# Weight abs-mean loads moved to the ScalarE DMA queue with their own semaphores, and the abs, quantisation and second-half x-normalisation schedules re-spread

A Trainium2 kernel in raw Bass for eight cores, reviewed for correctness before it was run.

## The reference

~~~python
import numpy as np
import jax
import jax.numpy as jnp
def _softmax(x, axis=-1):
    return jax.nn.softmax(x, axis=axis)
def _gelu(x):
    return jax.nn.gelu(x, approximate=True)
def _silu(x):
    return jax.nn.silu(x)
def _sigmoid(x):
    return jax.nn.sigmoid(x)
def _layernorm(x, axis=-1, eps=1e-5):
    m = jnp.mean(x, axis=axis, keepdims=True)
    v = jnp.var(x, axis=axis, keepdims=True)
    return (x - m) / jnp.sqrt(v + eps)
def _scatter_add(tgt, idx, src, axis=0):
    return tgt.at[idx].add(src)
def _segment_sum(src, seg, n):
    return jax.ops.segment_sum(src, seg, n)
kernel_name = 'mk_recurrent_d1_jaxref_2048_cbf732'
def setup_inputs(seed: int = 0):
    np.random.seed(seed)
    _w = jnp.asarray
    def _L0_attn_setup():
        import jax, jax.numpy as jnp
        import numpy as np
        D_MODEL = 2048
        NHEAD = 16
        LN_EPS = 1e-05
        key = jax.random.key(seed)
        ks = jax.random.split(key, 6)
        scale = 1.0 / np.sqrt(D_MODEL)
        return {'x': jax.random.normal(ks[0], (4, 4096, D_MODEL), dtype=jnp.float32), 'Wq': jax.random.normal(ks[1], (D_MODEL, D_MODEL), dtype=jnp.float32) * scale, 'Wv': jax.random.normal(ks[2], (D_MODEL, D_MODEL), dtype=jnp.float32) * scale, 'Wg': jax.random.normal(ks[3], (D_MODEL, D_MODEL), dtype=jnp.float32) * scale, 'Wo': jax.random.normal(ks[4], (D_MODEL, D_MODEL), dtype=jnp.float32) * scale, 'beta': jnp.full((NHEAD,), -0.2, dtype=jnp.float32), 'ln_g': jnp.ones((D_MODEL,), dtype=jnp.float32), 'ln_b': jnp.zeros((D_MODEL,), dtype=jnp.float32)}
    _L0_attn_in = _L0_attn_setup()
    def _L0_ffn_setup():
        import jax, jax.numpy as jnp
        import numpy as np
        DIM = 2048
        INNER = 4 * DIM
        EPS = 1e-05
        def simple_rms_norm(x):
            d = x.shape[-1]
            n = jnp.linalg.norm(x, axis=-1, keepdims=True)
            return x / jnp.maximum(n, 1e-12) * jnp.sqrt(jnp.asarray(d, x.dtype))
        def activation_quant(x):
            scale = 127.0 / jnp.clip(jnp.max(jnp.abs(x), axis=-1, keepdims=True), EPS)
            return jnp.clip(jnp.round(x * scale), -128, 127) / scale
        def weight_quant(w):
            scale = 1.0 / jnp.clip(jnp.mean(jnp.abs(w)), EPS)
            return jnp.clip(jnp.round(w * scale), -1, 1) / scale
        def ste(x, q):
            return x + jax.lax.stop_gradient(q - x)
        def bitlinear158(x, w):
            xn = simple_rms_norm(x)
            xq = ste(xn, activation_quant(xn))
            wq = ste(w, weight_quant(w))
            return jnp.einsum('bsi,oi->bso', xq, wq)
        key = jax.random.key(seed)
        k1, k2, k3 = jax.random.split(key, 3)
        x = jax.random.normal(k1, (4, 2048, DIM), dtype=jnp.float32)
        w1 = jax.random.normal(k2, (INNER, DIM), dtype=jnp.float32) * DIM ** (-0.5)
        w2 = jax.random.normal(k3, (DIM, INNER), dtype=jnp.float32) * INNER ** (-0.5)
        return {'x': x, 'w1': w1, 'w2': w2}
    _L0_ffn_in = _L0_ffn_setup()
    _d = {
        "L0_attn_x": _L0_attn_in["x"],
        "L0_attn_Wq": _L0_attn_in["Wq"],
        "L0_attn_Wv": _L0_attn_in["Wv"],
        "L0_attn_Wg": _L0_attn_in["Wg"],
        "L0_attn_Wo": _L0_attn_in["Wo"],
        "L0_attn_beta": _L0_attn_in["beta"],
        "L0_attn_ln_g": _L0_attn_in["ln_g"],
        "L0_attn_ln_b": _L0_attn_in["ln_b"],
        "L0_ffn_w1": _L0_ffn_in["w1"],
        "L0_ffn_w2": _L0_ffn_in["w2"],
    }
    _x0 = _d["L0_attn_x"]
    _d["L0_attn_x"] = jax.random.normal(jax.random.fold_in(jax.random.key(seed), 1), (2, 16384, 2048), dtype=_x0.dtype)
    del _x0
    return _d
def reference(L0_attn_x, L0_attn_Wq, L0_attn_Wv, L0_attn_Wg, L0_attn_Wo, L0_attn_beta, L0_attn_ln_g, L0_attn_ln_b, L0_ffn_w1, L0_ffn_w2):
    def _L0_attn_ref(x, Wq, Wv, Wg, Wo, beta, ln_g, ln_b):
        import jax, jax.numpy as jnp
        import numpy as np
        D_MODEL = 2048
        NHEAD = 16
        LN_EPS = 1e-05
        B, S, D = x.shape
        H = NHEAD
        Dh = D // H
        q = (x @ Wq).reshape(B, S, H, Dh)
        v = (x @ Wv).reshape(B, S, H, Dh)
        lam = jax.nn.sigmoid(beta)[None, :, None]
        v_t = jnp.moveaxis(v, 1, 0)
        def step(prev, vt):
            new = lam * prev + vt
            return (new, new)
        _, rest = jax.lax.scan(step, v_t[0], v_t[1:])
        states = jnp.concatenate([v_t[:1], rest], axis=0)
        states = jnp.moveaxis(states, 0, 1)
        y = (q * states).reshape(B, S, D)
        mu = jnp.mean(y, axis=-1, keepdims=True)
        var = jnp.var(y, axis=-1, keepdims=True)
        y = (y - mu) * jax.lax.rsqrt(var + LN_EPS) * ln_g + ln_b
        gate = jax.nn.silu(x @ Wg)
        y = y * gate
        return y @ Wo
    def _L0_ffn_ref(x, w1, w2):
        import jax, jax.numpy as jnp
        import numpy as np
        DIM = 2048
        INNER = 4 * DIM
        EPS = 1e-05
        def simple_rms_norm(x):
            d = x.shape[-1]
            n = jnp.linalg.norm(x, axis=-1, keepdims=True)
            return x / jnp.maximum(n, 1e-12) * jnp.sqrt(jnp.asarray(d, x.dtype))
        def activation_quant(x):
            scale = 127.0 / jnp.clip(jnp.max(jnp.abs(x), axis=-1, keepdims=True), EPS)
            return jnp.clip(jnp.round(x * scale), -128, 127) / scale
        def weight_quant(w):
            scale = 1.0 / jnp.clip(jnp.mean(jnp.abs(w)), EPS)
            return jnp.clip(jnp.round(w * scale), -1, 1) / scale
        def ste(x, q):
            return x + jax.lax.stop_gradient(q - x)
        def bitlinear158(x, w):
            xn = simple_rms_norm(x)
            xq = ste(xn, activation_quant(xn))
            wq = ste(w, weight_quant(w))
            return jnp.einsum('bsi,oi->bso', xq, wq)
        h = jax.nn.gelu(bitlinear158(x, w1), approximate=False)
        h = jax.nn.gelu(h, approximate=False)
        return bitlinear158(h, w2)
    x = L0_attn_x
    xn = _layernorm(x, axis=-1)
    s = _L0_attn_ref(xn, L0_attn_Wq, L0_attn_Wv, L0_attn_Wg, L0_attn_Wo, L0_attn_beta, L0_attn_ln_g, L0_attn_ln_b)
    g = _silu(_L0_ffn_ref(xn, L0_ffn_w1, L0_ffn_w2))
    x = x + s * g
    return x
~~~

## The kernel before

This version passed the check below.

Parts that the change does not touch are left out, as marked.

~~~python
import numpy as np
import ml_dtypes
import concourse.bass as bass
import concourse.mybir as mybir
from concourse.bass_utils import run_bass_kernel_spmd
from contextlib import ExitStack
F32 = mybir.dt.float32
BF16 = mybir.dt.bfloat16
FP8 = mybir.dt.float8e4
I32 = mybir.dt.int32
AF = mybir.ActivationFunctionType
ALU = mybir.AluOpType
AX = mybir.AxisListType
D = 2048
INNER = 8192
NCORE = 8
TOK = 4096
PREF = 12288
NPT = PREF // 128
NT = 512
LN_EPS = 1e-5
SQD = 45.254833995939045
SQI = 90.50966799187809
Q, GV, GG, GO = 0, 1, 2, 3
ABS_SHARE = {0: 24, 1: 90, 2: 100, 3: 42}
QUANT_SHARE = {0: 36, 1: 20, 2: 20, 3: 32, 4: 20}
EARLY = 8
NE = EARLY // 2
SPLIT = 5
EARLY_AT = (0, 4, 10)
HR = 64 + EARLY
class Tally:
    def __init__(self, sem, table):
        self.sem, self.n, self.table = sem, 0, table
    def up(self, *name, k=1):
        self.n += k
        if name:
            self.table[name] = self.n
        return k
    def mark(self, *name):
        self.table[name] = self.n
    def at(self, *name):
        return self.table.get(name, 1)
def share(total, s, steps=64):
    return range(total * s // steps, total * (s + 1) // steps)
ABS_BASE = {0: 0, 1: 24, 2: 114, 3: 214}
QUANT_BASE = {0: 0, 1: 36, 2: 56, 3: 76, 4: 108}
def abs_share(st, s):
    if st == 0:
        return [ABS_BASE[0] + g for g in share(ABS_SHARE[0], s - 48, 16)] if s >= 48 else []
    return [ABS_BASE[st] + g for g in share(ABS_SHARE[st], s)]
PREF_HOME = [0, 1, 2, 3, 0, 1, 2, 3, 0, 1, 2, 4, 0, 1, 2, 4, 0, 1, 4, 0, 1, 4, 0, 1]
def slot_step(k):
    return 16 + (k - 12) * 30 // 12
def slot_at(s):
    return [k for k in range(12, 25) if slot_step(k) == s]
def home_before(g):
    old = [i for i in range(g) if PREF_HOME[i] == PREF_HOME[g]]
    return old[-1] if old else -1
def o0_step(i):
    return 5 + i * 58 // 63
def o0_chunks(s):
    return [divmod(i + 64, 16) for i in range(64) if o0_step(i) == s]
def quant_steps(st, s):
    if st == Q:
        return share(QUANT_SHARE[Q], s, 56) if s < 56 else []
    return share(QUANT_SHARE[st], s)
def ring_attn(hf, st, c):
    return 64 * hf + 16 * st + c
def ring_up(b, k):
    if b == 0:
        return 128 + k
    if k >= NE:
        return 192 + 88 * (b - 1) + k
    return 160 + k if b == 1 else 224 + 88 * (b - 2) + k
def ring_down(b, r):
    if b == 0:
        return 160 + NE + r
    return 224 + 88 * (b - 1) + (NE if b < 7 else 0) + r
PASSES = ("M2", "M5", "M4", "M3", "M1", "M6", "M7")
COMBO = {"M2": 0, "M5": 1, "M1": 2, "M6": 3, "M7": 4}
T_PAIR = {2: ((1, 0), (0, 0), -1), 3: ((0, 1), (1, 1), -1), 4: ((0, 0), (1, 1), 1),
          5: ((0, 0), (0, 1), 1), 6: ((1, 0), (1, 1), 1)}
W_PAIR = ((2, 3, 1), (0, 1, 1), (0, 3, 1), (2, 0, -1), (1, 3, -1))
QUADRANT = ((1, 0), (0, 1), (1, 1), (0, 0))
# ... lines 86 to 90 left out
QUADS = ((0,), (1, 2), (3, 4), (5,))
# ... lines 92 to 112 left out
def _program(nc, tables):
    def dt(name, shape, dtyp, kind):
        return nc.dram_tensor(name, shape, dtyp, kind=kind).ap()
# ... lines 116 to 132 left out
    with ExitStack() as ctx:
# ... lines 134 to 137 left out
        OX, OY, ORING, OZ = 0, 65536, 131072, 147456
        OXT, OROW, OMACC, OBG, OQST, OP, OSM = 163840, 172032, 176128, 178176, 194560, 198656, 206848
# ... lines 140 to 149 left out
        macc = [at("macc0", 512, F32, OMACC), at("macc1", 512, F32, OP + 4096)]
        bg = [at(f"bg{i}", 1024, F32, OBG + 4096 * i) for i in range(4)]
        bgi = [at(f"bgi{i}", 1024, I32, OBG + 4096 * i) for i in range(4)]
        pf = [[at(f"pf{h}{j}", 2048, BF16, home + 4096 * j) for j in range(4)]
# ... lines 154 to 205 left out
        MEAN = small("MEAN", 32)
        VAR = small("VAR", 32)
        RS = small("RS", 32)
        AQ = small("AQ", 32)
# ... lines 210 to 220 left out
        ptm = small("ptm", 4)
        expc = [small(f"expc{i}", 64) for i in range(2)]
        BASE = [small(f"BASE{i}", 64, BF16) for i in range(2)]
        zsum = small("zsum", 8)
        cons = small("cons", 2)
        wcol = small("wcol", 8)
        fh = small("fh", 32)
        assert OSM + spot[0] <= 212800, spot[0]
        ps = [ctx.enter_context(nc.psum_tensor(f"ps{i}", [128, 512], F32)) for i in range(8)]
        def tally(name):
            return Tally(ctx.enter_context(nc.semaphore(name)), tables.setdefault(name, {}))
        T = tally("t_done")
        V = tally("v_done")
        S = tally("s_done")
        CL = tally("consts_loaded")
        XS = [tally(f"x_loaded{i}") for i in range(4)]
        XT = [tally(f"xt_loaded{i}") for i in range(4)]
        XP = [tally(f"xq_loaded{i}") for i in range(4)]
        P = tally("p_done")
        PF = [[tally(f"pref_loaded{h}{j}") for j in range(4)] for h in range(5)]
        BG = [tally(f"bg_loaded{i}") for i in range(4)]
        RG = [tally(f"ring_loaded{i}") for i in range(4)]
        RF = [tally(f"wq_loaded{i}") for i in range(4)]
        QS = [tally(f"quant_stored{i}") for i in range(2)]
        SS = [tally(f"s_stored{i}") for i in range(2)]
        XR = [tally(f"res_loaded{i}") for i in range(4)]
        SI = [tally(f"s_loaded{i}") for i in range(4)]
        OS = [tally(f"out_stored{i}") for i in range(4)]
        CI = [tally(f"quad_loaded{i}") for i in range(4)]
        CS = [tally(f"combo_stored{i}") for i in range(4)]
        def xn_at(c, n):
            return xn[:, 2048 * c + 512 * n:2048 * c + 512 * n + 512]
        def y_at(c, n):
            return y[:, 2048 * c + 512 * n:2048 * c + 512 * n + 512]
        def tok(t, n):
            return t[:, 512 * n:512 * n + 512]
        def h_at(b, ic):
            i = (64 * b + ic) % HR
            return y[:, 512 * i:512 * i + 512] if i < 64 else hx[:, 512 * (i - 64):512 * (i - 64) + 512]
        def up_bank(blk, ic):
            return ic % 4 if ic >= EARLY and blk < 2 else 4 + ic % 4
# ... lines 262 to 269 left out
        def e2_half(th):
            return e2b[:, 256 * th:256 * th + 256].rearrange("p (o t) -> p o t", o=1).broadcast_to([128, 2, 256])
        def bg_src(g):
            i, hh = g // 2, g % 2
            if i < 64:
# ... lines 275 to 288 left out
        def sync(b):
            def load_x(n, m):
                i = 4 * n + m
                if n == 4 and m < 2:
                    b.wait_ge(V.sem, V.at("yg", 0, 63))
                elif i >= 4:
                    b.wait_ge(V.sem, V.at("xst", i - 4 if i < 6 else i - 2))
                r = 512 * n + 128 * m
                k = xs_at(i)
                b.dma_start(out=xs[k][:, :], in_=x_d[r:r + 128, :]).then_inc(XS[k].sem, XS[k].up("x", i, k=16))
            def load_xt(n, c):
                i = 16 * n + c
                if i >= 4:
                    b.wait_ge(P.sem, P.at("xn", i - 4))
                    b.wait_ge(S.sem, S.at("xsq", i - 4))
                b.dma_start(out=xt[i % 4][:, :], in_=xT_d[n, c]).then_inc(XT[i % 4].sem, XT[i % 4].up("xt", i, k=16))
            def load_xq(blk, c):
                i = 128 + 16 * blk + c
                if i < 132:
                    b.wait_ge(P.sem, P.at("xn", i - 4))
                else:
                    b.wait_ge(V.sem, V.at("xqi", i - 4))
                b.wait_ge(S.sem, S.at("xq", i - 4) if i >= 132 else S.at("xsq", i - 4))
                b.dma_start(out=xt[i % 4][:, :], in_=xT_d[blk, c]).then_inc(XT[i % 4].sem, XT[i % 4].up("xt", i, k=16))
            def load_bg(g, k):
                if g < 4:
                    b.wait_ge(T.sem, T.at("pz", 22))
                elif g < 260:
                    b.wait_ge(S.sem, S.at("abs", g - 4))
                else:
                    b.wait_ge(V.sem, V.at("qf", g - 4))
                b.dma_start(out=bg[g % 4][:, :], in_=bg_src(k)).then_inc(BG[g % 4].sem, BG[g % 4].up("bg", g, k=16))
            def store_quant(j):
                b.wait_ge(V.sem, V.at("quant", j))
                b.dma_start(out=quant_dst(j), in_=qst[j % 2][:, :]).then_inc(QS[j % 2].sem, QS[j % 2].up("q", j, k=16))
            def load_pair(j):
                if j >= 2:
                    store_quant(j - 2)
                for hh in range(2):
                    load_bg(256 + 2 * j + hh, 2 * j + hh)
            for m in range(4):
                load_x(0, m)
            for dst, src in ((ident, ident_i), (iota, iota_i), (beta, beta_i), (lng, lng_i), (lnb, lnb_i)):
                b.dma_start(out=dst[:, :], in_=src).then_inc(CL.sem, CL.up(k=16))
            b.dma_start(out=id16[0:16, :], in_=id16_i).then_inc(CL.sem, CL.up("all", k=16))
            for n in range(4):
                for c in range(16):
                    load_xt(n, c)
                    if n < 3 and c in (1, 2, 5, 8):
                        load_x(n + 1, (1, 2, 5, 8).index(c))
            for s in range(48, 64):
                for g in abs_share(0, s):
                    load_bg(g, g)
            for st in (GV, GG, GO):
                for s in range(64):
                    for g in abs_share(st, s):
                        load_bg(g, g)
                    if st == GO:
                        if s < 4:
                            load_x(4, s)
                            load_xt(4, s)
                        for n, c in o0_chunks(s):
                            if (n, c) < (7, 12):
                                load_xt(n + (c + 4) // 16, (c + 4) % 16)
                            if n < 7 and c in (1, 2, 5, 8):
                                load_x(n + 1, (1, 2, 5, 8).index(c))
            for st in range(4):
                for s in range(64):
                    for j in quant_steps(st, s):
                        load_pair(QUANT_BASE[st] + j)
                    if st == GO and s % 2 == 1:
                        load_xq(s // 32, (s // 2) % 16)
            b.wait_ge(QS[0].sem, QS[0].at("q", 62))
            b.wait_ge(QS[1].sem, QS[1].at("q", 63))
            def load_ring(r, src):
                b.wait_ge(T.sem, T.at("blk", r - 4))
                b.dma_start(out=wf[r % 4][:, :], in_=src).then_inc(RF[r % 4].sem, RF[r % 4].up("w", r, k=16))
            for blk in range(8):
                for k in range(0 if blk == 0 else NE, 32):
                    load_ring(ring_up(blk, k), wq1_d[k])
                    if blk == 0 and k >= 3:
                        for j in share(QUANT_SHARE[4], k - 3, 32):
                            load_pair(QUANT_BASE[4] + j)
                if blk == 0:
                    for k in range(29, 32):
                        for j in share(QUANT_SHARE[4], k, 32):
                            load_pair(QUANT_BASE[4] + j)
                    store_quant(126)
                    store_quant(127)
                if blk < 7:
                    for k in range(NE):
                        load_ring(ring_up(blk + 1, k), wq1_d[k])
                if blk == 0:
                    for i in range(2):
                        b.wait_ge(QS[i].sem, QS[i].at("q", 126 + i))
                if blk == 0:
                    for r in range(32):
                        load_ring(ring_down(0, r), wq2_d[r])
                for r in range(56 if blk else 0):
                    m, qd = PASSES[r // 8], r % 8
                    if m in COMBO:
                        if blk == 1:
                            i = (5 * qd + COMBO[m]) % 4
                            b.wait_ge(CS[i].sem, CS[i].at("c", qd, COMBO[m]))
                        load_ring(ring_down(blk, r), wqs_d[COMBO[m], qd])
                    else:
                        load_ring(ring_down(blk, r), wq2_d[quad_tile(qd, 3 if m == "M4" else 0)])
            for i in range(4):
                b.wait_ge(OS[i].sem, OS[i].at("o", 7, 12 + i))
        def pool(b):
# ... lines 399 to 403 left out
            def load_pref(g):
                old = home_before(g)
                if old >= 0:
                    b.wait_ge(T.sem, T.at("pz", old))
                elif PREF_HOME[g] == 4:
                    b.wait_ge(V.sem, V.at("xst", 15))
                for i in range(4 * g, 4 * g + 4):
                    t, sem = pref(i)
                    b.dma_start(out=t[:, :], in_=xp_d[128 * i:128 * i + 128, :]).then_inc(sem.sem, sem.up("p", i, k=16))
            def x_norm(n, c):
                i = 16 * n + c
                b.wait_ge(V.sem, V.at("xc", i))
                if n >= 4 and c == 0:
                    b.wait_ge(T.sem, T.at("mm", 0, GG, 60 + n - 4))
                b.tensor_tensor(xn_at(c, n % 4), xt[i % 4][:, :], rsb[:, :], ALU.mult).then_inc(P.sem, P.up("xn", i))
            def add_sum(hf, s):
# ... lines 420 to 451 left out
            for r in range(16, 19):
                load_w(0, GV, r - 16)
            for k in range(16, 128):
                if k + 3 < 128:
                    load_w((k + 3) // 64, (k + 3) // 16 % 4, (k + 3) % 16)
                hf, st, c = k // 64, k // 16 % 4, k % 16
                if st == GV:
                    for s in range(4 * c, 4 * c + 4):
                        add_sum(hf, s)
                        if c > 0:
                            add_square(hf, s)
                if st == GO:
                    if hf == 0:
                        for s in range(4 * c, 4 * c + 4):
                            for xnn, xc in o0_chunks(s):
                                x_norm(xnn, xc)
                    b.wait_ge(S.sem, S.at("ev", hf, GO, 4 * c + 3))
                    b.dma_start(out=s_d[hf, c], in_=sst[c % 2][:, :]
                                ).then_inc(SS[c % 2].sem, SS[c % 2].up("s", hf, c, k=16))
# ... lines 471 to 561 left out
        def vector(b):
# ... lines 563 to 685 left out
            def pref_part(k, q):
                if q == 0:
                    if k > 0:
                        pref_var(k - 1)
                    if k < 24:
                        pref_expc(k)
                elif q == 1:
                    if k > 0:
                        pref_bias(k - 1)
                    if k < 24:
                        pref_stats(k, 0)
                elif q == 3 and k < 24:
                    pref_stats(k, 1)
            def q_rows(blk, banks):
# ... lines 700 to 703 left out
            def q_chunk(blk, c):
                i = 128 + 16 * blk + c
                X = XT[i % 4] if blk < 2 else XP[i % 4]
# ... lines 707 to 749 left out
            def quant_pair(j):
# ... lines 751 to 757 left out
                V.mark("quant", j)
            def quant_share(st, s, n=64):
                for j in (quant_steps(st, s) if n == 64 else share(QUANT_SHARE[st], s, n)):
                    quant_pair(QUANT_BASE[st] + j)
            for hf in range(2):
                if hf == 1:
                    b.wait_ge(S.sem, S.at("abs", 255))
                    own()
                    b.reduce_sum(wcol[:, 0:1], absw[:, 0:128], AX.X).then_inc(V.sem, V.up())
# ... lines 767 to 773 left out
                    for s in range(64):
                        if s == 0:
                            x_final(7, 5)
                            own()
                            b.tensor_scalar(E1[:, :], E1[:, :], wcol[:, 2:3], None, ALU.mult).then_inc(V.sem, V.up("e1"))
                        quant_share(Q, s)
                for s, (c, n) in enumerate(steps(hf, GV)):
                    if hf == 0 and n == 0:
                        b.wait_ge(T.sem, T.at("carry", c))
                        own()
                        b.tensor_copy(carry[:, c:c + 1], ps[4][:, c:c + 1]).then_inc(V.sem, V.up("carry", c))
                    b.wait_ge(T.sem, T.at("mm", hf, GV, s))
                    b.wait_ge(S.sem, S.at("ev", hf, Q, 63))
                    if hf == 1 and s < 2:
# ... lines 788 to 796 left out
                    if hf == 1:
                        quant_share(GV, s)
                for n in range(4):
                    b.wait_ge(T.sem, T.at("ymean", hf, n))
# ... lines 801 to 813 left out
                def gated(s):
                    c1, n1 = divmod(s, 4)
                    b.wait_ge(S.sem, S.at("ev", hf, GG, s))
                    b.wait_ge(V.sem, V.at("nrm2", hf, s))
                    b.scalar_tensor_tensor(y_at(c1, n1), nrmt[s % 2][:, :], lnb[:, c1:c1 + 1], gate[s % 4][:, :],
                                           ALU.add, ALU.mult).then_inc(V.sem, V.up("yg", hf, s))
                for s, (c, n) in enumerate(steps(hf, GG)):
                    own()
                    b.tensor_tensor(nrmt[s % 2][:, :], y_at(c, n), tok(sumy, n), ALU.subtract
# ... lines 823 to 830 left out
                    if hf == 1:
                        quant_share(GG, s)
                gated(63)
                for s in range(64):
# ... lines 835 to 845 left out
                    else:
                        if s in (3, 36):
                            q_rows(s // 32, (5, 6, 7))
                        if s % 2 == 1 and s > 3:
                            k = (s - 5) // 2
                            q_chunk(k // 16, k % 16)
                        quant_share(GO, s)
            for k in (30, 31):
                q_chunk(1, k % 16)
# ... lines 855 to 863 left out
            def up_stats(blk, ic):
# ... lines 865 to 873 left out
                if blk > 0 and ic == 0:
                    b.tensor_copy(hsum[p][:, :], hsq[i % 2][:, :]).then_inc(V.sem, V.up("acc", blk, ic))
                elif blk > 0:
                    b.tensor_tensor(hsum[p][:, :], hsum[p][:, :], hsq[i % 2][:, :], ALU.add
                                    ).then_inc(V.sem, V.up("acc", blk, ic))
# ... lines 879 to 888 left out
            def combo(qd, piece):
# ... lines 890 to 896 left out
                if q == 0:
                    if 5 * qd + i >= 4:
                        b.wait_ge(CS[k].sem, CS[k].at("c", (5 * qd + i - 4) // 5, (5 * qd + i - 4) % 5))
                    elif qd + i == 0:
                        for h in range(2):
                            b.wait_ge(QS[h].sem, QS[h].at("q", 126 + h))
# ... lines 903 to 971 left out
                t_ops(blk, 5, 0, 16)
                b.wait_ge(T.sem, T.at("pass", blk, 4))
                for i in range(4):
                    b.tensor_tensor(part(d, i), part(d, i), ps[i][:, :], ALU.add).then_inc(V.sem, V.up())
                    b.tensor_tensor(part(c11, i), part(c11, i), ps[i][:, :], ALU.add).then_inc(V.sem, V.up("m1", blk))
                t_ops(blk, 5, 16, 32)
                t_ops(blk, 6, 0, 16)
                b.wait_ge(T.sem, T.at("pass", blk, 5))
                for i in range(4):
                    out_unit(blk, 8 + i, ps[4 + i][:, :], part(d, i))
                t_ops(blk, 6, 16, 32)
                b.wait_ge(T.sem, T.at("pass", blk, 6))
                for i in range(4):
                    out_unit(blk, 12 + i, ps[i][:, :], part(c11, i))
                V.mark("c11", blk)
            for blk in range(8):
                for ic in range(EARLY if blk else 0, 64):
                    up_scale(blk, ic)
                    if ic >= (EARLY + 2 if blk else 2):
                        up_stats(blk, ic - 2)
                    if blk == 0 and ic % 2 == 1:
                        quant_share(4, ic // 2, 32)
                    if blk == 1:
                        qd, pieces = combo_at(ic)
                        for piece in pieces:
                            combo(qd, piece)
                    if 1 <= blk < 7:
                        if ic == q_row_step(blk) + 1:
                            q_rows(blk + 1, (4, 5, 6) if blk == 1 else (0, 1, 2))
                        for k in range(16):
                            if q_step(blk, k) == ic:
                                q_chunk(blk + 1, k)
                up_stats(blk, 62)
                up_stats(blk, 63)
                if blk < 7:
                    up_scale(blk + 1, 0)
                    up_scale(blk + 1, 1)
                b.wait_ge(T.sem, T.at("hfin", blk))
                own()
                b.reduce_max(fh[:, 0:4], ps[0][:, :].rearrange("p (m f) -> p m f", m=4), AX.X).then_inc(V.sem, V.up())
                b.tensor_copy(fh[:, 4:8], ps[1][:, 0:4]).then_inc(V.sem, V.up())
                own()
# ... lines 1014 to 1060 left out
        def scalar(b):
# ... lines 1062 to 1107 left out
            def pref_part(k, q):
                if q == 0 and k > 0:
                    pref_ln(k - 1)
                elif q == 1 and k > 0:
                    pref_base(k - 1)
                if k < 24:
                    pref_pass(k, q)
            def evac(hf, st, s, c, n, bank):
                b.wait_ge(T.sem, T.at("mm", hf, st, s))
                if st == Q:
                    if hf == 1 and s == 0:
                        b.wait_ge(T.sem, T.at("mm", 0, GO, 63))
                    b.activation(y_at(c, n), ps[bank][:, :], AF.Copy).then_inc(S.sem, S.up("ev", hf, st, s))
                elif st == GG:
                    if s >= 4:
                        b.wait_ge(V.sem, V.at("yg", hf, s - 4))
                    elif s == 0:
                        b.wait_ge(V.sem, V.at("kept", hf, 15))
                    b.activation(gate[s % 4][:, :], ps[bank][:, :], AF.Silu).then_inc(S.sem, S.up("ev", hf, st, s))
                else:
                    if n == 0 and c >= 2:
                        b.wait_ge(SS[c % 2].sem, SS[c % 2].at("s", hf, c - 2))
                    elif n == 0:
                        b.wait_ge(V.sem, V.at("yg", hf, 63))
                    b.activation(sst[c % 2][:, 512 * n:512 * n + 512], ps[bank][:, :], AF.Copy
                                 ).then_inc(S.sem, S.up("ev", hf, st, s))
            def absmean(st, s):
                for g in abs_share(st, s):
                    b.wait_ge(BG[g % 4].sem, BG[g % 4].at("bg", g))
                    b.activation(bg[g % 4][:, :], bg[g % 4][:, :], AF.Abs, accum_out=absw[:, g:g + 1]
                                 ).then_inc(S.sem, S.up("abs", g))
            def quant_scale(st, s, n=64):
                for j in (quant_steps(st, s) if n == 64 else share(QUANT_SHARE[st], s, n)):
                    j += QUANT_BASE[st]
                    for g in (256 + 2 * j, 257 + 2 * j):
                        b.wait_ge(BG[g % 4].sem, BG[g % 4].at("bg", g))
                        if g == 256:
                            b.wait_ge(V.sem, V.at("wscale"))
                        b.activation(bgi[g % 4][:, :], bg[g % 4][:, :], AF.Copy,
                                     scale=wcol[:, 4:5] if j < 64 else wcol[:, 5:6]).then_inc(S.sem, S.up("qs", g))
            order = q0_steps()
            x_rs(0)
            for n in range(4):
                for c in range(16):
                    x_sq(n, c)
                    if c < 15 and c % 5 < 4:
                        pref_part(3 * n + c // 5, c % 5)
                    if n > 0 and c in (2, 4, 6, 8):
                        s = 4 * (n - 1) + (2, 4, 6, 8).index(c)
# ... lines 1157 to 1184 left out
            def q_conv(blk, c):
                i = 128 + 16 * blk + c
                b.wait_ge(V.sem, V.at("xqi", i))
                if blk < 2 and c == 0:
                    b.wait_ge(T.sem, T.at("mm", 1, GG, 63))
                b.activation(xq[blk % 2][:, 512 * c:512 * c + 512], xti[i % 4][:, :], AF.Copy
                             ).then_inc(S.sem, S.up("xq", i))
            for hf in range(2):
                if hf == 1:
                    for s, (c, n) in enumerate(steps(1, Q)):
# ... lines 1195 to 1197 left out
                        if s >= 2:
                            quant_scale(Q, s - 2)
                for s, (c, n) in enumerate(steps(hf, GV)):
                    b.wait_ge(V.sem, V.at("y", hf, s))
                    if s >= 6:
# ... lines 1203 to 1208 left out
                        b.activation(sqt[s % 2][:, :], y_at(c, n), AF.Square).then_inc(S.sem, S.up("ysq", hf, s))
                    if hf == 0:
                        absmean(GV, s)
                    else:
                        quant_scale(GV, s)
                for s, (c, n) in enumerate(steps(hf, GG)):
                    evac(hf, GG, s, c, n, s % 4)
                    if s == 3:
                        for k in range(4):
                            b.wait_ge(V.sem, V.at("yvar", hf, k))
                            b.activation(tok(sumq, k), tok(sumq, k), AF.Ln, bias=eps).then_inc(S.sem, S.up())
                            own()
                            b.activation(tok(sumq, k), tok(sumq, k), AF.Exp, scale=-0.5).then_inc(S.sem, S.up("yrs", hf, k))
                    if hf == 0:
                        absmean(GG, s)
                    else:
                        quant_scale(GG, s)
                for s, (c, n) in enumerate(steps(hf, GO)):
                    evac(hf, GO, s, c, n, s % 4)
                    if hf == 0:
                        if s == 4:
                            x_rs(4)
                        for xnn, xc in o0_chunks(s):
                            x_sq(xnn, xc)
                            if xnn > 4 and xc == 3:
                                x_nrm(xnn - 1)
                            if xnn < 7 and xc == 11:
                                x_rs(xnn + 1)
                        absmean(GO, s)
                    else:
                        if s % 2 == 1 and s > 3:
                            k = (s - 5) // 2
                            q_conv(k // 16, k % 16)
                        quant_scale(GO, s)
            for k in (30, 31):
                q_conv(1, k % 16)
            def square(blk, ic):
                i = 64 * blk + ic
                b.wait_ge(S.sem, S.at("h", i))
                if i >= 2:
                    b.wait_ge(V.sem, V.at("acc", (i - 2) // 64, (i - 2) % 64))
                    if i < 66:
                        b.wait_ge(P.sem, P.at("hsum", i - 2))
                b.activation(hsq[i % 2][:, :], h_at(blk, ic), AF.Square).then_inc(S.sem, S.up("hsq", i))
            def up_act(blk, ic):
                i = 64 * blk + ic
                b.wait_ge(V.sem, V.at("u", blk, ic))
                if i >= 2:
                    b.wait_ge(S.sem, S.at("h", i - 2))
                b.activation(g1[i % 2][:, :], ut[i % 2][:, :], AF.Gelu).then_inc(S.sem, S.up("g1", i))
                if ic > 0 and not (blk and ic == EARLY):
                    square(blk, ic - 1)
                b.wait_ge(S.sem, S.at("g1", i))
                b.activation(h_at(blk, ic), g1[i % 2][:, :], AF.Gelu).then_inc(S.sem, S.up("h", i))
                if ic == 63:
                    square(blk, ic)
            for blk in range(8):
                for ic in range(EARLY if blk else 0, 64):
                    up_act(blk, ic)
                    if blk == 0 and ic % 2 == 1:
                        quant_scale(4, ic // 2, 32)
                    if 1 <= blk < 7:
                        for k in range(16):
                            if q_step(blk, k) == ic:
                                q_conv(blk + 1, k)
                if blk < 7:
                    up_act(blk + 1, 0)
                    up_act(blk + 1, 1)
                b.wait_ge(V.sem, V.at("hn2", blk))
                b.activation(fh[:, 8:16], fh[:, 0:8], AF.Sqrt).then_inc(S.sem, S.up("hnrm", blk))
                if blk < 7:
                    for ic in range(2, SPLIT):
                        up_act(blk + 1, ic)
                for n in range(128 if blk else 64):
                    if blk < 7 and n in EARLY_AT:
                        up_act(blk + 1, SPLIT + EARLY_AT.index(n))
                    for p, at_n, dst in ((0, 90, m2), (1, 122, m5)):
                        if n == at_n:
                            b.wait_ge(T.sem, T.at("pass", blk, p))
                            for i in range(4):
                                b.activation(dst[blk % 2][:, 512 * i:512 * i + 512], ps[4 * p + i][:, :], AF.Copy
# ... lines 1290 to 1311 left out
        def tensor(b):
# ... lines 1313 to 1340 left out
            def project(hf, st, s, c, n, bank):
                r = ring_attn(hf, st, c)
                src = y_at if st == GO else xn_at
                b.wait_ge(RG[r % 4].sem, RG[r % 4].at("w", r))
                for dc in range(16):
# ... lines 1346 to 1390 left out
            for hf in range(2):
                if hf == 1:
                    for s, (c, n) in enumerate(steps(1, Q)):
                        if s == 1:
# ... lines 1395 to 1397 left out
                            x_maxes(7, 5)
                        b.wait_ge(S.sem, S.at("ev", 1, Q, s - 4) if s >= 4 else S.at("ev", 0, GO, 60 + s))
                        b.wait_ge(P.sem, P.at("xn", 16 * (4 + n) + 15))
                        project(1, Q, s, c, n, s % 4)
                for s, (c, n) in enumerate(steps(hf, GV)):
                    r = ring_attn(hf, GV, c)
                    if s >= 4:
                        b.wait_ge(V.sem, V.at("scan", hf, s - 4))
# ... lines 1406 to 1408 left out
                    if hf == 0 and n == 0:
# ... lines 1410 to 1415 left out
                        mm.then_inc(T.sem, T.up("carry", c))
                    project(hf, GV, s, c, n, s % 4)
                for s, (c, n) in enumerate(steps(hf, GG)):
                    if s >= 4:
                        b.wait_ge(S.sem, S.at("ev", hf, GG, s - 4))
                    else:
                        b.wait_ge(V.sem, V.at("scan", hf, 60 + s))
                    project(hf, GG, s, c, n, s % 4)
                    if s == 2:
                        for k in range(4):
                            b.wait_ge(P.sem, P.at("sumy", hf, 60 + k))
                            b.matmul(ps[4 + k][:, :], ones[:, :], tok(sumy, k), start=True, stop=True
                                     ).then_inc(T.sem, T.up("ymean", hf, k))
                    if s == 3:
                        for k in range(4):
                            b.wait_ge(P.sem, P.at("sumq", hf, 60 + k))
                            b.wait_ge(V.sem, V.at("ymean", hf, k))
                            b.matmul(ps[4 + k][:, :], ones[:, :], tok(sumq, k), start=True, stop=True
                                     ).then_inc(T.sem, T.up("ymsq", hf, k))
                for s, (c, n) in enumerate(steps(hf, GO)):
                    if hf == 0:
                        if s == 5:
                            x_rows(4, (6, 7))
                        for xnn, xc in o0_chunks(s):
                            if xnn > 4 and xc == 0:
                                x_maxes(xnn - 1, 5)
                            if xnn < 7 and xc == 15:
                                x_rows(xnn + 1, (6, 7))
                    elif s in (2, 34):
                        q_rows(s // 32, (5, 6, 7))
                    b.wait_ge(S.sem, S.at("ev", hf, GO, s - 4) if s >= 4 else S.at("ev", hf, GG, 60 + s))
                    if c == 0:
                        b.wait_ge(V.sem, V.at("yg", hf, 60 + n))
                    project(hf, GO, s, c, n, s % 4)
            def up(blk, ic):
                r = ring_up(blk, ic // 2)
                bank = up_bank(blk, ic)
                if ic >= EARLY + 4 or 4 <= ic < EARLY:
                    b.wait_ge(V.sem, V.at("u", blk, ic - 4))
                elif ic >= EARLY and blk == 0:
                    b.wait_ge(S.sem, S.at("ev", 1, GO, 60 + ic - EARLY))
                elif ic >= EARLY and blk == 1:
                    b.wait_ge(V.sem, V.at("v", 0, 8 + ic - EARLY))
                elif ic >= EARLY:
                    b.wait_ge(V.sem, V.at("sum", blk - 1, 8 + ic - EARLY))
                elif blk == 0:
                    b.wait_ge(V.sem, V.at("qrow", 1, 2))
                elif blk == 1:
                    b.wait_ge(V.sem, V.at("u", 0, EARLY - 4 + ic))
                elif blk == 2:
                    b.wait_ge(V.sem, V.at("qrow", 2, 2))
                else:
# ... lines 1468 to 1478 left out
            def down_fast(blk):
                for p in range(7):
                    if p == 0:
                        b.wait_ge(V.sem, V.at("e2", blk))
                    elif p == 1 and blk < 7:
                        b.wait_ge(V.sem, V.at("u", blk + 1, EARLY - 1))
                    elif p == 2:
                        b.wait_ge(S.sem, S.at("m2", blk))
                    elif p == 3:
                        b.wait_ge(S.sem, S.at("m5", blk))
                    elif p == 4:
                        b.wait_ge(V.sem, V.at("c21", blk))
                    elif p == 5:
                        b.wait_ge(V.sem, V.at("c12", blk))
                    elif p == 6:
                        b.wait_ge(V.sem, V.at("m1", blk))
                    for qd in range(8):
# ... lines 1496 to 1498 left out
                        for kc in range(8 * a, 8 * a + 8):
                            if p == 0:
                                src = h_at(blk, kc)[:, 0:256]
                            elif p == 1:
                                src = h_at(blk, 32 + kc)[:, 256:512]
                            else:
                                src = t_at(32 * (p - 2) + kc)
                            if pz == 0 and p < 2:
                                b.wait_ge(S.sem, S.at("hq", blk, 32 * p + kc))
                            elif pz == 0:
                                b.wait_ge(V.sem, V.at("t", blk, p, kc))
                            for j in range(4):
# ... lines 1511 to 1516 left out
            for blk in range(8):
# ... lines 1518 to 1549 left out
                for pz in range(0 if blk else 4):
                    if pz == 0:
                        b.wait_ge(V.sem, V.at("e2", 0))
                    elif pz == 1:
                        b.wait_ge(V.sem, V.at("u", 1, EARLY - 1))
                    else:
# ... lines 1556 to 1585 left out
def _blocks(W):
    K, M = W.shape
# ... lines 1588 to 1622 left out
~~~

## The change

The abs-mean pass over w1 and w2 streams 256 tiles through the four `bg` buffers. Its loads now go out from the ScalarE queue next to the `AF.Abs` activations that consume them, three tiles ahead and counted on a new semaphore set `BA`. The sync queue then carries only x and quantisation traffic in that phase. Abs work shifts from the GO stage to GV and GG, x normalisation for the second half starts at GO step 9 instead of 5, and the last 20 quantisation pairs finish in 26 double-steps of block 0 instead of 32.

~~~diff
--- before.py
+++ after.py
@@ -21,9 +21,9 @@
 LN_EPS = 1e-5
 SQD = 45.254833995939045
 SQI = 90.50966799187809
 Q, GV, GG, GO = 0, 1, 2, 3
-ABS_SHARE = {0: 24, 1: 90, 2: 100, 3: 42}
+ABS_SHARE = {0: 24, 1: 96, 2: 106, 3: 30}
 QUANT_SHARE = {0: 36, 1: 20, 2: 20, 3: 32, 4: 20}
 EARLY = 8
 NE = EARLY // 2
 SPLIT = 5
@@ -42,9 +42,9 @@
     def at(self, *name):
         return self.table.get(name, 1)
 def share(total, s, steps=64):
     return range(total * s // steps, total * (s + 1) // steps)
-ABS_BASE = {0: 0, 1: 24, 2: 114, 3: 214}
+ABS_BASE = {0: 0, 1: 24, 2: 120, 3: 226}
 QUANT_BASE = {0: 0, 1: 36, 2: 56, 3: 76, 4: 108}
 def abs_share(st, s):
     if st == 0:
         return [ABS_BASE[0] + g for g in share(ABS_SHARE[0], s - 48, 16)] if s >= 48 else []
@@ -57,9 +57,9 @@
 def home_before(g):
     old = [i for i in range(g) if PREF_HOME[i] == PREF_HOME[g]]
     return old[-1] if old else -1
 def o0_step(i):
-    return 5 + i * 58 // 63
+    return 9 + i * 54 // 63
 def o0_chunks(s):
     return [divmod(i + 64, 16) for i in range(64) if o0_step(i) == s]
 def quant_steps(st, s):
     if st == Q:
@@ -237,8 +237,9 @@
         XT = [tally(f"xt_loaded{i}") for i in range(4)]
         XP = [tally(f"xq_loaded{i}") for i in range(4)]
         P = tally("p_done")
         PF = [[tally(f"pref_loaded{h}{j}") for j in range(4)] for h in range(5)]
+        BA = [tally(f"abs_loaded{i}") for i in range(4)]
         BG = [tally(f"bg_loaded{i}") for i in range(4)]
         RG = [tally(f"ring_loaded{i}") for i in range(4)]
         RF = [tally(f"wq_loaded{i}") for i in range(4)]
         QS = [tally(f"quant_stored{i}") for i in range(2)]
@@ -310,11 +311,9 @@
                     b.wait_ge(V.sem, V.at("xqi", i - 4))
                 b.wait_ge(S.sem, S.at("xq", i - 4) if i >= 132 else S.at("xsq", i - 4))
                 b.dma_start(out=xt[i % 4][:, :], in_=xT_d[blk, c]).then_inc(XT[i % 4].sem, XT[i % 4].up("xt", i, k=16))
             def load_bg(g, k):
-                if g < 4:
-                    b.wait_ge(T.sem, T.at("pz", 22))
-                elif g < 260:
+                if g < 260:
                     b.wait_ge(S.sem, S.at("abs", g - 4))
                 else:
                     b.wait_ge(V.sem, V.at("qf", g - 4))
                 b.dma_start(out=bg[g % 4][:, :], in_=bg_src(k)).then_inc(BG[g % 4].sem, BG[g % 4].up("bg", g, k=16))
@@ -335,15 +334,10 @@
                 for c in range(16):
                     load_xt(n, c)
                     if n < 3 and c in (1, 2, 5, 8):
                         load_x(n + 1, (1, 2, 5, 8).index(c))
-            for s in range(48, 64):
-                for g in abs_share(0, s):
-                    load_bg(g, g)
-            for st in (GV, GG, GO):
+            for st in (GO,):
                 for s in range(64):
-                    for g in abs_share(st, s):
-                        load_bg(g, g)
                     if st == GO:
                         if s < 4:
                             load_x(4, s)
                             load_xt(4, s)
@@ -365,15 +359,12 @@
                 b.dma_start(out=wf[r % 4][:, :], in_=src).then_inc(RF[r % 4].sem, RF[r % 4].up("w", r, k=16))
             for blk in range(8):
                 for k in range(0 if blk == 0 else NE, 32):
                     load_ring(ring_up(blk, k), wq1_d[k])
-                    if blk == 0 and k >= 3:
-                        for j in share(QUANT_SHARE[4], k - 3, 32):
+                    if blk == 0 and 3 <= k < 29:
+                        for j in share(QUANT_SHARE[4], k - 3, 26):
                             load_pair(QUANT_BASE[4] + j)
                 if blk == 0:
-                    for k in range(29, 32):
-                        for j in share(QUANT_SHARE[4], k, 32):
-                            load_pair(QUANT_BASE[4] + j)
                     store_quant(126)
                     store_quant(127)
                 if blk < 7:
                     for k in range(NE):
@@ -988,10 +979,10 @@
                 for ic in range(EARLY if blk else 0, 64):
                     up_scale(blk, ic)
                     if ic >= (EARLY + 2 if blk else 2):
                         up_stats(blk, ic - 2)
-                    if blk == 0 and ic % 2 == 1:
-                        quant_share(4, ic // 2, 32)
+                    if blk == 0 and ic % 2 == 1 and ic < 52:
+                        quant_share(4, ic // 2, 26)
                     if blk == 1:
                         qd, pieces = combo_at(ic)
                         for piece in pieces:
                             combo(qd, piece)
@@ -1130,11 +1121,20 @@
                     elif n == 0:
                         b.wait_ge(V.sem, V.at("yg", hf, 63))
                     b.activation(sst[c % 2][:, 512 * n:512 * n + 512], ps[bank][:, :], AF.Copy
                                  ).then_inc(S.sem, S.up("ev", hf, st, s))
+            def load_abs(g):
+                if g < 4:
+                    b.wait_ge(T.sem, T.at("pz", 22))
+                else:
+                    b.wait_ge(S.sem, S.at("abs", g - 4))
+                b.dma_start(out=bg[g % 4][:, :], in_=bg_src(g)).then_inc(BA[g % 4].sem, BA[g % 4].up("bg", g, k=16))
             def absmean(st, s):
                 for g in abs_share(st, s):
-                    b.wait_ge(BG[g % 4].sem, BG[g % 4].at("bg", g))
+                    if g + 3 < 256:
+                        for k in range(0 if g == 0 else g + 3, g + 4):
+                            load_abs(k)
+                    b.wait_ge(BA[g % 4].sem, BA[g % 4].at("bg", g))
                     b.activation(bg[g % 4][:, :], bg[g % 4][:, :], AF.Abs, accum_out=absw[:, g:g + 1]
                                  ).then_inc(S.sem, S.up("abs", g))
             def quant_scale(st, s, n=64):
                 for j in (quant_steps(st, s) if n == 64 else share(QUANT_SHARE[st], s, n)):
@@ -1225,9 +1225,9 @@
                         quant_scale(GG, s)
                 for s, (c, n) in enumerate(steps(hf, GO)):
                     evac(hf, GO, s, c, n, s % 4)
                     if hf == 0:
-                        if s == 4:
+                        if s == 8:
                             x_rs(4)
                         for xnn, xc in o0_chunks(s):
                             x_sq(xnn, xc)
                             if xnn > 4 and xc == 3:
@@ -1264,10 +1264,10 @@
                     square(blk, ic)
             for blk in range(8):
                 for ic in range(EARLY if blk else 0, 64):
                     up_act(blk, ic)
-                    if blk == 0 and ic % 2 == 1:
-                        quant_scale(4, ic // 2, 32)
+                    if blk == 0 and ic % 2 == 1 and ic < 52:
+                        quant_scale(4, ic // 2, 26)
                     if 1 <= blk < 7:
                         for k in range(16):
                             if q_step(blk, k) == ic:
                                 q_conv(blk + 1, k)
@@ -1433,9 +1433,9 @@
                             b.matmul(ps[4 + k][:, :], ones[:, :], tok(sumq, k), start=True, stop=True
                                      ).then_inc(T.sem, T.up("ymsq", hf, k))
                 for s, (c, n) in enumerate(steps(hf, GO)):
                     if hf == 0:
-                        if s == 5:
+                        if s == 9:
                             x_rows(4, (6, 7))
                         for xnn, xc in o0_chunks(s):
                             if xnn > 4 and xc == 0:
                                 x_maxes(xnn - 1, 5)
~~~

## The check

The check is the build for the chip, then a run in the instruction-level simulator with its race detector on. The run must end, and the outputs must be finite and agree with the reference within bounds. The ways it can end:

A. it passes
B. a data race: two accesses to the same memory (SBUF, PSUM or DRAM) that nothing orders, a PSUM bank conflict among them
C. a semaphore race: a wait that different increments can meet, or an increment or clear that is not ordered with a wait and can change what the wait sees
D. deadlock or hang: instructions wait on each other for ever, whether the build finds the cycle, the simulator stops, or the run times out
E. NaN or inf turns up in an output or on the way
F. wrong values: finite, but they differ from the reference by more than the check allows
G. a read of memory that was never written or still holds another tile's data, or an access out of bounds
H. the build refuses the kernel: no space, an operand or instruction that the hardware rules do not allow, or a check of the builder such as low-precision accumulation
I. the chip stops the program with an error

## The review, before the run

**`bg` buffers, abs phase (most changed).** ScalarE now both issues the DMA and reads the tile. For g=0, `range(0 if g == 0 else g + 3, g + 4)` issues 0..3. For g=1..252 it issues exactly g+3, and `g + 3 < 256` stops it after tile 255. All 256 tiles load once.
- Load k≥4 waits `S.at("abs", k - 4)`. At trip g that is abs g-1, already ahead in the same stream, so there is no self-wait.
- Loads 0..3 keep the old guard `T.at("pz", 22)` against the prefetch tiles. Abs tile 0 already waited on `pz` 22 through sync at the same Q step 48, so no new cycle appears.

**Semaphores `BA` and `BG`.** `BA[i]` is raised only by ScalarE DMAs and `BG[i]` only by sync DMAs, starting at g=256. Load g+4 goes out only after abs g, which waited for load g, so each `BA` semaphore has one DMA in flight. The Trainium skill, "DMA: Bandwidth & Descriptors", warns that two DMAs in flight on one semaphore can satisfy a wait early; that cannot happen here. Issuing from ACT is hardware descriptor generation, which that page allows. The listed tallies total about 77, below 256.

**Handover to quantisation.** `if g < 260: b.wait_ge(S.sem, S.at("abs", g - 4))` gives abs 252..255 for g=256..259, since sync calls `load_bg` only from 256 on. Abs 252 itself waited on its `BA` load, so the two queues' writes to `bg[0]` are ordered.

**Shares.** 24+96+106+30=256, and the bases 0, 24, 120, 226 match. Every `absw` column is written before VectorE's wait on abs 255.

**Quantisation tail.** Sync uses `share(20, k - 3, 26)` for k=3..28. ScalarE and VectorE use `ic // 2` for odd ic up to 51. All three cover indices 0..25 and pairs 108..127.
- At most one pair falls on an index, so pair j-2 sits at index m-2 or earlier when sync reaches pair j at index m.
- Sync then waits for VectorE at about ic=2m-3, which needs ring tile m-2. Tile m+3 is already issued, so there is no cycle.
- Stores 126 and 127 still follow, and the `QS` waits before `wq2_d` reads are unchanged.

**x schedule (least trust).** `9 + i*54//63` runs from 9 to 63 and puts chunks 7m and 7m+1 in one step. The danger is TensorE waiting, before `project(s)`, on ScalarE work that follows `evac(s)`.
- `x_rs(4)` at ScalarE step 8 precedes `x_rows(4)` at TensorE step 9.
- Later `x_rs` steps are 18, 32 and 45, against `x_rows` at 21, 35 and 49.
- `x_maxes` runs at 22, 36 and 50, while the preceding chunk 15 falls at 21, 35 and 49, never in the same step.
- Chunks (4,14) and (4,15) now share step 21. That would matter only if `x_rows(5)` waited for the last chunk's VectorE work. The visible schedule feeds it from `x_rs(5)`, and the 4096 bytes at `OROW` have room for two row tiles in SBUF, so banks 6 and 7 look free early. Its body is not shown.

**Pool and sync in GO.** `x_norm` for steps 4c..4c+3 runs before the wait on `ev` 4c+3. `xt` tile i+4 needs `xsq` i, whose step is at least three earlier, so ScalarE reaches it without Pool's current store. Evacuation at 4c needs only store c-2. The `(7, 12)` load limit and chunk order are unchanged. VectorE's hidden GO lines may keep an older step number for `x_rows(4)`; that still precedes chunk 0.

**xs and xt reuse.** Sync reaches `load_x(4, 0)` sooner, but it still waits `V.at("yg", 0, 63)`, and every later load follows it in program order.

**Numerics and shapes.** Tile contents, dtypes, accumulation columns and scales are the same; only issue places and times move.

Chances: A 90%, B 2%, C 1%, D 4%, E 0.5%, F 1%, G 0.5%, H 0.5%, I 0.5%.
Forecast: A.

## The result

The version passed the check. It also gave the right result on a Trainium2 chip.

## An earlier try

An earlier version of this change deadlocked:

~~~text
DeadlockException: Deadlock detected!
simulate(): machine quiescent with 5 timeline(s) still parked — deadlock:
  core 0 I-22442: parked on SemWait { wait: SyncWait { sync_type: semaphore, id: 137, ant_name: Some("bg_loaded0"), wait_mode: sem_ge_imm, wait_value: Some(1040), wait_reg: None }, receive_overhead_ns: 4 }
  core 0 I-3205: parked on SemWait { wait: SyncWait { sync_type: semaphore, id: 100, ant_name: Some("t_done"), wait_mode: sem_ge_imm, wait_value: Some(164), wait_reg: None }, receive_overhead_ns: 8 }
  core 0 I-33670: parked on SemWait { wait: SyncWait { sync_type: semaphore, id: 102, ant_name: Some("s_done"), wait_mode: sem_ge_imm, wait_value: Some(345), wait_reg: None }, receive_overhead_ns: 12 }
  core 0 I-432: parked on SemWait { wait: SyncWait { sync_type: semaphore, id: 101, ant_name: Some("v_done"), wait_mode: sem_ge_imm, wait_value: Some(1132), wait_reg: None }, receive_overhead_ns: 0 }
  core 0 I-7897: parked on SemWait { wait: SyncWait { sync_type: semaphore, id: 100, ant_name: Some("t_done"), wait_mode: sem_ge_imm, wait_value: Some(173), wait_reg: None }, receive_overhead_ns: 11 }
  Core 0: DVE waits for PE, PE waits for ACT, ACT waits for SP, SP waits for DVE.
[cut]
~~~

From that version to this one:

~~~diff
--- before.py
+++ after.py
@@ -232,18 +232,19 @@
         T = tally("t_done")
         V = tally("v_done")
         S = tally("s_done")
         CL = tally("consts_loaded")
         XS = [tally(f"x_loaded{i}") for i in range(4)]
         XT = [tally(f"xt_loaded{i}") for i in range(4)]
         XP = [tally(f"xq_loaded{i}") for i in range(4)]
         P = tally("p_done")
         PF = [[tally(f"pref_loaded{h}{j}") for j in range(4)] for h in range(5)]
+        BA = [tally(f"abs_loaded{i}") for i in range(4)]
         BG = [tally(f"bg_loaded{i}") for i in range(4)]
         RG = [tally(f"ring_loaded{i}") for i in range(4)]
         RF = [tally(f"wq_loaded{i}") for i in range(4)]
         QS = [tally(f"quant_stored{i}") for i in range(2)]
         SS = [tally(f"s_stored{i}") for i in range(2)]
         XR = [tally(f"res_loaded{i}") for i in range(4)]
         SI = [tally(f"s_loaded{i}") for i in range(4)]
         OS = [tally(f"out_stored{i}") for i in range(4)]
         CI = [tally(f"quad_loaded{i}") for i in range(4)]
@@ -1120,25 +1121,25 @@
                     elif n == 0:
                         b.wait_ge(V.sem, V.at("yg", hf, 63))
                     b.activation(sst[c % 2][:, 512 * n:512 * n + 512], ps[bank][:, :], AF.Copy
                                  ).then_inc(S.sem, S.up("ev", hf, st, s))
             def load_abs(g):
                 if g < 4:
                     b.wait_ge(T.sem, T.at("pz", 22))
                 else:
                     b.wait_ge(S.sem, S.at("abs", g - 4))
-                b.dma_start(out=bg[g % 4][:, :], in_=bg_src(g)).then_inc(BG[g % 4].sem, BG[g % 4].up("bg", g, k=16))
+                b.dma_start(out=bg[g % 4][:, :], in_=bg_src(g)).then_inc(BA[g % 4].sem, BA[g % 4].up("bg", g, k=16))
             def absmean(st, s):
                 for g in abs_share(st, s):
                     if g + 3 < 256:
                         for k in range(0 if g == 0 else g + 3, g + 4):
                             load_abs(k)
-                    b.wait_ge(BG[g % 4].sem, BG[g % 4].at("bg", g))
+                    b.wait_ge(BA[g % 4].sem, BA[g % 4].at("bg", g))
                     b.activation(bg[g % 4][:, :], bg[g % 4][:, :], AF.Abs, accum_out=absw[:, g:g + 1]
                                  ).then_inc(S.sem, S.up("abs", g))
             def quant_scale(st, s, n=64):
                 for j in (quant_steps(st, s) if n == 64 else share(QUANT_SHARE[st], s, n)):
                     j += QUANT_BASE[st]
                     for g in (256 + 2 * j, 257 + 2 * j):
                         b.wait_ge(BG[g % 4].sem, BG[g % 4].at("bg", g))
                         if g == 256:
                             b.wait_ge(V.sem, V.at("wscale"))
~~~

## Which parts matter

Each of these was run through the same check:

- the change without its part at lines 25 to 46 (from `ABS_SHARE = {0: 24, 1: 90, 2: 100, 3: 42}`) of the kernel before: passed the check
- the change without its part at lines 314 to 345 (from `if g < 4:`) of the kernel before: failed with a data race ("RaceCondition: Single-core race (core 0) / WRITE(bg0_67) without proper synchronization with prior op WRITE(bg0_67) that updates bg_loaded0 to 16, but this WRITE only waited on bg_loaded0 >= 0. Both are SDMA packets (numbered per (queue, engine) ring, over the whole run, in the order their producers registered them): prior is packets on HWDGE queue of SP (qSPDynamicHW) engines 0,1,2,3,4,5,6,7,8,9,10,11,12,13,14,15 (#86 on engine 0); current is packets on HWDGE queue of Activation (qActDynamicHW) engines 0,1,2,3,4,5,6,7,8,9,10,11,12,13,14,15 (#0 on engine")
- the change without its part at lines 1134 to 1229 (from `def absmean(st, s):`) of the kernel before: deadlocked ("DeadlockException: Deadlock detected! / simulate(): machine quiescent with 5 timeline(s) still parked — deadlock: /   core 0 I-22434: parked on SemWait { wait: SyncWait { sync_type: semaphore, id: 141, ant_name: Some("bg_loaded0"), wait_mode: sem_ge_imm, wait_value: Some(1), wait_reg: None }, receive_overhead_ns: 4 }")

## Why

**Separate semaphores for the two queues.** This is what the earlier try decides. `Tally.up` hands out target values in the order in which the program text calls it, and `sync` stands before `scalar`. Sync keeps 256 quantisation loads: 128 pairs of two halves, so 64 per semaphore.

With ScalarE's loads counted on `BG` too, sync's calls took `BG[0]` up to 64 × 16 = 1024. The target for abs tile 0 then became 1040, and the tool shows exactly that: `bg_loaded0`, `wait_value: Some(1040)`.

ScalarE reaches tile 0 at Q step 48, the first step of `abs_share(0, s)`. Sync's first load on `bg_loaded0` stands after its GO x loop, behind `b.wait_ge(S.sem, S.at("abs", g - 4))`, which for g=256 means abs 252. Abs 252 comes later in ScalarE's own stream. When ScalarE waited, only its own load of tile 0 could have raised the count, to 16.

With `BA`, tile 0 waits for 16 and tile g for 16 × (g // 4 + 1). Each `BA` semaphore is raised from one queue only, in the order in which its targets were counted. The part of the diff shown between the two versions is this split and nothing else.

**One loader per tile.** Sync must stop loading abs tiles. The run that kept sync's old abs loops failed with a race: the Activation queue wrote `bg0` with no wait on SP's write to it.

The run without the ScalarE part deadlocked the other way. Nobody loaded abs tiles, and `return self.table.get(name, 1)` turned the missing name into a wait for 1 on `bg_loaded0`. These two parts therefore go together.

**Load-ahead.** Trip g=0 issues tiles 0..3, and trip g issues g+3 until 255. Load g+3 waits for abs g-1, which stands earlier in the same stream, so the wait cannot block on itself. It also orders the new write into the buffer after the last read of it. Looking four ahead instead would have made trip g wait for abs g, which it had not yet issued (not run).

**Handover to quantisation.** Loads 256..259 wait for abs 252..255, and each of those had waited for its own `BA` load. That chain orders SP's writes after Activation's writes and ScalarE's reads. Without the `g < 260` branch, these first sync loads would lose that wait (not run).

**Shares.** 24 + 96 + 106 + 30 = 256, with bases 0, 24, 120 and 226. The run with the old shares and bases also passed, so this part only moves work. Changing the shares but not the bases would visit tiles 114..119 and 214..219 twice and leave out 244..255 (not run).

**Quantisation tail.** Sync, ScalarE and VectorE all use `share(20, m, 26)` with m = 0..25. A mismatch in one engine would change its order of pairs against ring tiles (not run).

**x schedule.** ScalarE's `x_rs` falls at steps 8, 18, 32 and 45. TensorE's matching `x_rows` falls at 9, 21, 35 and 49. The order holds at each pair.

**Not settled.** No run isolates `o0_step` and TensorE's step 9, or the 26-step tail. The left-out part at lines 1134 to 1229 also held the `x_rs(4)` step, but that run stopped on `bg_loaded0`, so it says nothing about the step. Which sync line waited for `v_done` 1132 in the earlier try is not pinned down. The first V wait after sync's opening x loops is `V.at("yg", 0, 63)`, which fits.

## On a chip

A simulator pass leaves open the real timing of the two DMA queues, which, by the Trainium skill's "DMA: Bandwidth & Descriptors", run on the same 16 engines and can complete out of order. Here the reuse orders rest on full completion counts and compute semaphores in the code, and the stated result says that this version was also right on a Trainium2 chip. Whether the move saves time is shown by nothing above.

## The review in hindsight

The forecast of A was right. The deciding step was the pair of checks that "`BA[i]` is raised only by ScalarE DMAs and `BG[i]` only by sync DMAs" and that load g+3 waits for abs g-1, "already ahead in the same stream". The handover line for 256..259 closed the remaining buffer order.

One gap in the reasoning: the split was credited only with keeping a single DMA in flight per semaphore. The earlier try shows a different need. One DMA in flight at a time held there as well, yet it deadlocked, because `Tally.up` counts in program-text order and `sync` comes before `scalar`. Reading `self.n += k` against the order of the engine functions shows this: 64 sync loads × 16, then tile 0 at 1040.

The x schedule was named as deserving the least trust. Its step numbers check out, and no run tested that part alone.

## What to carry to other kernels

When loads move from one queue to another, check how the semaphore targets are counted, not only who waits for whom. A counter advanced while the engine programs are written out follows text order, and a semaphore shared by two engines can then demand at an early step increments that come much later. Give each issuing queue its own semaphores, one per buffer in flight, remove the old loads together with adding the new ones, and look for a default wait value that hides a missing producer.
